# A change to a kernel

A Trainium2 kernel in Tile. Each change is traced through the code before it is run; then its result is given, and at the end why.

## The reference

~~~python
import numpy as np
import jax
import jax.numpy as jnp
def _softmax(x, axis=-1):
    return jax.nn.softmax(x, axis=axis)
def _gelu(x):
    return jax.nn.gelu(x, approximate=True)
def _silu(x):
    return jax.nn.silu(x)
def _sigmoid(x):
    return jax.nn.sigmoid(x)
def _layernorm(x, axis=-1, eps=1e-05):
    m = jnp.mean(x, axis=axis, keepdims=True)
    v = jnp.var(x, axis=axis, keepdims=True)
    return (x - m) / jnp.sqrt(v + eps)
def _scatter_add(tgt, idx, src, axis=0):
    return tgt.at[idx].add(src)
def _segment_sum(src, seg, n):
    return jax.ops.segment_sum(src, seg, n)
kernel_name = 'mk_gnn_resnorm_d1_gnn_r8_b32963'
def setup_inputs(seed: int=0):
    np.random.seed(seed)
    _w = jnp.asarray
    def _rec_inputs():
        import jax
        import jax.numpy as jnp
        _gk = jax.random.key(seed)
        x = -0.000202 + 1 * jax.random.normal(jax.random.fold_in(_gk, 1), (6250, 128), jnp.float32)
        src = jax.random.randint(jax.random.fold_in(_gk, 2), (100000,), 0, 6250, jnp.int32)
        dst = jax.random.randint(jax.random.fold_in(_gk, 3), (100000,), 0, 6250, jnp.int32)
        _o = jnp.argsort(dst, stable=True)
        src = src[_o]
        dst = dst[_o]
        edge_attr_4 = 0.000714719 + 1.00021 * jax.random.normal(jax.random.fold_in(_gk, 11), (100000, 4), jnp.float32)
        return (x, src, dst, edge_attr_4)
    x, src, dst, edge_attr_4 = _rec_inputs()
    def _L0_gnn_setup():
        import jax, jax.numpy as jnp
        import numpy as np
        N = 6250
        E = 100000
        H = 128
        ED = 4
        def layer_norm(x, g, b, eps=1e-05):
            mu = jnp.mean(x, axis=-1, keepdims=True)
            var = jnp.mean(jnp.square(x - mu), axis=-1, keepdims=True)
            return (x - mu) * jax.lax.rsqrt(var + eps) * g + b
        key = jax.random.key(seed)
        ks = jax.random.split(key, 12)
        def lin(k, fan_in, fan_out):
            bound = 1.0 / np.sqrt(fan_in)
            kw, kb = jax.random.split(k)
            W = jax.random.uniform(kw, (fan_in, fan_out), minval=-bound, maxval=bound, dtype=jnp.float32)
            b = jax.random.uniform(kb, (fan_out,), minval=-bound, maxval=bound, dtype=jnp.float32)
            return (W, b)
        node_features = jax.random.normal(ks[0], (N, H), dtype=jnp.float32)
        edge_index = jax.random.randint(ks[1], (2, E), 0, N, dtype=jnp.int32)
        edge_features = jax.random.normal(ks[2], (E, ED), dtype=jnp.float32)
        mW1, mb1 = lin(ks[3], 2 * H + ED, H)
        mW2, mb2 = lin(ks[4], H, H)
        uW1, ub1 = lin(ks[5], 2 * H, H)
        uW2, ub2 = lin(ks[6], H, H)
        ln_g = jnp.ones((H,), dtype=jnp.float32)
        ln_b = jnp.zeros((H,), dtype=jnp.float32)
        return {'node_features': node_features, 'edge_features': edge_features, 'mW1': mW1, 'mb1': mb1, 'mW2': mW2, 'mb2': mb2, 'uW1': uW1, 'ub1': ub1, 'uW2': uW2, 'ub2': ub2, 'ln_g': ln_g, 'ln_b': ln_b, 'edge_index': edge_index}
    _L0_gnn_all = _L0_gnn_setup()
    _L0_gnn_in = {k: v for k, v in _L0_gnn_all.items() if k in ('mW1', 'mb1', 'mW2', 'mb2', 'uW1', 'ub1', 'uW2', 'ub2', 'ln_g', 'ln_b')}
    del _L0_gnn_all
    return {'x': x, 'src': src, 'dst': dst, 'edge_attr_4': edge_attr_4, 'L0_gnn_mW1': _L0_gnn_in['mW1'], 'L0_gnn_mb1': _L0_gnn_in['mb1'], 'L0_gnn_mW2': _L0_gnn_in['mW2'], 'L0_gnn_mb2': _L0_gnn_in['mb2'], 'L0_gnn_uW1': _L0_gnn_in['uW1'], 'L0_gnn_ub1': _L0_gnn_in['ub1'], 'L0_gnn_uW2': _L0_gnn_in['uW2'], 'L0_gnn_ub2': _L0_gnn_in['ub2'], 'L0_gnn_ln_g': _L0_gnn_in['ln_g'], 'L0_gnn_ln_b': _L0_gnn_in['ln_b']}
def reference(x, src, dst, edge_attr_4, L0_gnn_mW1, L0_gnn_mb1, L0_gnn_mW2, L0_gnn_mb2, L0_gnn_uW1, L0_gnn_ub1, L0_gnn_uW2, L0_gnn_ub2, L0_gnn_ln_g, L0_gnn_ln_b):
    import jax
    import jax.numpy as jnp
    def _L0_gnn_ref(node_features, edge_features, mW1, mb1, mW2, mb2, uW1, ub1, uW2, ub2, ln_g, ln_b, edge_index):
        import jax, jax.numpy as jnp
        import numpy as np
        N = 6250
        E = 100000
        H = 128
        ED = 4
        def layer_norm(x, g, b, eps=1e-05):
            mu = jnp.mean(x, axis=-1, keepdims=True)
            var = jnp.mean(jnp.square(x - mu), axis=-1, keepdims=True)
            return (x - mu) * jax.lax.rsqrt(var + eps) * g + b
        src = edge_index[0]
        dst = edge_index[1]
        msg_in = jnp.concatenate([node_features[src], node_features[dst], edge_features], axis=1)
        h = jax.nn.silu(msg_in @ mW1 + mb1)
        messages = h @ mW2 + mb2
        aggregated = jax.ops.segment_sum(messages, dst, num_segments=N)
        upd_in = jnp.concatenate([node_features, aggregated], axis=1)
        u = jax.nn.silu(upd_in @ uW1 + ub1)
        updated = u @ uW2 + ub2
        return layer_norm(node_features + updated, ln_g, ln_b)
    edge_index = jnp.stack([src, dst])
    x = _layernorm(x + _L0_gnn_ref(x, edge_attr_4, L0_gnn_mW1, L0_gnn_mb1, L0_gnn_mW2, L0_gnn_mb2, L0_gnn_uW1, L0_gnn_ub1, L0_gnn_uW2, L0_gnn_ub2, L0_gnn_ln_g, L0_gnn_ln_b, edge_index), axis=-1)
    return x
~~~

## The kernel

This version passes the check below. Parts that the changes do not touch are left out, as marked.

~~~python
from contextlib import ExitStack
from bisect import bisect_right
from math import ceil, floor, prod, sqrt
import concourse.bass as bass
import concourse.tile as tile
from concourse import mybir
from concourse.masks import make_identity
from concourse._compat import with_exitstack
F32 = mybir.dt.float32
I32 = mybir.dt.int32
F16 = mybir.dt.float16
BF16 = mybir.dt.bfloat16
# ... lines 13 to 18 left out
P = 128
EPS = 1e-5
IN_RANGE = "indices of nodes, which the reference takes to be in range"
# ... lines 22 to 40 left out
):
    nc = tc.nc
    N, H = x.shape
    E, ED = edge_attr.shape
    assert H == P and mW1.shape[0] == 2 * H + ED
    NT = -(-N // P)
    NP = NT * P
    G = 8
    GE = G * P
    NG = -(-E // GE)
    assert NG <= P
    W = 80
# ... lines 53 to 57 left out
    KA = 9 * ED
    K1 = KB + KA
    RB = 2
    AHEAD = 4
    LEAD = 3
    PACE = 3.5
    NEAR = 2.5
    RAW = 5
    NM = 4
    NST = 3
    NC = 10
    EC = E // NC
    EQ = 80
    EJ = EC // EQ
    TI = -(-E // P)
    SQ = 112
    SK = NG * G // SQ
    assert NG % RB == 0 and EC * NC == E and EJ * EQ == EC and SQ * SK == NG * G
    BN = 4
    batches = [(BN * k, BN) for k in range(NT // BN - 1)]
    rest_t = NT - BN * len(batches)
    batches += [(NT - rest_t, rest_t - 2), (NT - 2, 2)]
# ... lines 80 to 86 stand in the diff
    GR = 4
    C = GE // GR
    GT = C // P
    R = QN * GR
    RS = -(-R // 32) * 32
    SORTED = 8
    S0 = 96
# ... lines 94 to 104 stand in the diff
    assert RS <= P and W <= S0 and S0 + G * ED == P and listed[RAW] == RAW
    def turn_of(g):
        return listed.index(g)
    def stage_of(g):
        return next((j for j, l in enumerate(listed) if l >= g), len(listed))
    def pair_stage(k):
        return turn_of(k - 1)
    def b_stage(k):
        return stage_of(G * k - G // 2) - ROWS - 1
    def made_for(g):
        stage = pair_stage(g - by_sort[g] % 2) - ROWS if g in by_sort else turn_of(g) - LEAD - 2
        return max(k for k in range(NB) if k < 2 or b_stage(k) < stage)
    def end_of(k):
        return min(sum(n for _, n in batches[: k + 1]) * P, N)
    assert all(end_of(made_for(g)) >= min(N, g * GE * N // E + W + 60) for g in range(NG))
    def ahead(g, n):
        i = listed.index(g) + n
        return listed[i] if i < len(listed) else NG
    def window(b, quarter):
        def edge(node, sign):
            q = node * GE / N
            return q + sign * (sqrt(16 * max(q - q * q / GE, 0.0) + SLACK) + 1.5)
        lo = max(floor(edge(b * P, -1)), quarter * QB)
        hi = min(ceil(edge(min(b * P + P - 1, N - 1), 1)) + 1, quarter * QB + QB)
        return lo, hi
    consts = ctx.enter_context(tc.tile_pool(name="consts", bufs=1))
    dram = ctx.enter_context(tc.tile_pool(name="dram", bufs=1, space=DRAM))
    def groups(n, g):
        return [(i, min(g, n - i)) for i in range(0, n, g)]
    def tiles_of(g):
        return min(G, TI - g * G)
    def batch_of(g):
        return next(k for k in range(NB) if g <= last[k])
    def bcast(name, row):
        t = consts.tile([P, H], F32, name=name)
# ... lines 140 to 142 left out
    def counted(ins, to, share=1.0):
        work_at.append(work_at[-1] + share * max(P, prod(to.shape[1:])))
        product_at.append(ins)
    def matmul(to, *operands, share=1.0, **flags):
        counted(nc.tensor.matmul(to, *operands, **flags), to, share)
    def transpose(to, *operands):
        counted(nc.tensor.transpose(to, *operands), to)
    edges = ExitStack()
    edges.enter_context(tc.manual_schedule())
    kept = edges.enter_context(tc.tile_pool(name="kept", bufs=1))
    gath = edges.enter_context(tc.tile_pool(name="gath", bufs=AHEAD + 2))
    work = edges.enter_context(tc.tile_pool(name="edge", bufs=2))
    node = edges.enter_context(tc.tile_pool(name="node", bufs=2))
    ps = edges.enter_context(tc.tile_pool(name="edge_ps", bufs=2, space=PSUM))
    ps1 = edges.enter_context(tc.tile_pool(name="one_ps", bufs=1, space=PSUM))
    start = ExitStack()
    first = start.enter_context(tc.tile_pool(name="first", bufs=1, side="right"))
    GH = G // 2
    def half_bank():
        return ps.tile([P, GH, P], F32, name="pre", bufs=3)
# ... lines 163 to 166 left out
    def bank():
        return ps1.tile([P, BN, P], F32, name="pn", bufs=2)
# ... lines 169 to 172 left out
    w1 = consts.tile([P, 2, H], F32, name="w1")
# ... lines 174 to 184 left out
    def load_first(k):
# ... lines 186 to 188 left out
        else:
            load_x(eng, k, first, name="xf", bufs=NX)
# ... lines 191 to 196 left out
    ident = consts.tile([P, P], F32, name="ident")
# ... lines 198 to 202 left out
    src_i = consts.tile([P, NG, G], I32, name="src_i")
# ... lines 204 to 211 left out
    sd = dram.tile([4, QN * GE], F16, name="sd")
    xt_d = dram.tile([NB, P, BN * P], F32, name="xt_d")
    near_d = dram.tile([NG, GE], F16, name="near_d")
    ea_d = dram.tile([3 * ED, NG * GE], BF16, name="ea_d")
# ... lines 216 to 246 left out
    dst_l = first.tile([P, GE], I32, name="dst_l")
    full, rest = divmod(E, GE)
    low = full // 32 * 32
    if rest:
        nc.vector.memset(dst_l[low:NG], N)
    nc.sync.dma_start(dst_l[:low], dst[: low * GE].rearrange("(p j) -> p j", j=GE))
    for k in range(low, full):
        nc.sync.dma_start(
            dst_l[k : k + 1], dst[k * GE : (k + 1) * GE].rearrange("(o j) -> o j", o=1)
        )
    if rest:
        nc.sync.dma_start(
            dst_l[full : full + 1, :rest], dst[full * GE :].rearrange("(o j) -> o j", o=1)
        )
    dst_t, dst_l = dst_l, dst_l[:NG]
    w_row = ps1.tile([P, W], F32, name="w_row")
    A = kept.tile([P, NT, H], F32, name="A")
    nc.vector.tensor_copy(w_row, w_row_i)
    p_rows = consts.tile([P, G], F32, name="p_rows")
    nc.vector.tensor_copy(p_rows, p_row_i)
    p_col = p_rows[:, 0:1]
    p_less = consts.tile([P, G], F32, name="p_less")
    nc.vector.tensor_scalar(p_less, p_row_i, -1.0, None, op0=OP.mult)
    part_i = first.tile([P, 1], I32, name="part_i")
# ... lines 271 to 277 stand in the diff
    zero = consts.tile([P, 1], F32, name="zero")
    nc.vector.memset(zero, 0.0)
    third_i = first.tile([P, 1], I32, name="third_i")
    nc.vector.tensor_scalar(third_i, p_row_i[:, 0:1], 43.0, None, op0=OP.mult)
    nc.vector.tensor_scalar(third_i, third_i, 7, None, op0=OP.logical_shift_right)
    third = consts.tile([P, 1], F32, name="third")
    nc.vector.tensor_copy(third, third_i)
    rel = consts.tile([P, NG, G], F32, name="rel")
    base_p = consts.tile([P, NG], F32, name="base_p")
    base_i = consts.tile([1, NG], I32, name="base_i")
    quarter_i = consts.tile([1, NG, GR], I32, name="quarter_i")
    off_i = consts.tile([1, NG], I32, name="off_i")
    bad_i = consts.tile([1, 1], I32, name="bad_i")
    rel_s = consts.tile([P, QN, G], F32, name="rel_s")
    apart = first.tile([R, 1], F32, name="apart")
    def to_row(col, n):
        pt = narrow()
        transpose(pt[0:1, :n], col, ident[:n, :n])
        return pt[0:1, :n]
    parts = {}
    def halves():
        return bank().rearrange("p i f -> p (i f)"), selected()
    def lists_1():
        base_c = first.tile([NG, 1], F32, name="base_c")
        nc.vector.tensor_copy(base_c, dst_l[:, 0:1])
        rel_t = first.tile([P, GE], F32, name="rel_n")
        rel_n = rel_t[:NG]
        nc.vector.tensor_scalar(rel_n, dst_l, base_c, None, op0=OP.subtract)
        rel_h = first.tile([P, GE], F16, name="rel_h")
# ... lines 307 to 309 left out
        nc.vector.tensor_tensor(
            by_quarter(rel_h[:NG]), by_quarter(rel_n),
            by_quarter(rel_n)[:, :, 0:1].to_broadcast([NG, GR, QB]), op=OP.subtract,
# ... lines 313 to 325 left out
                    sum(n for _, n in batches[: k + 1]) * P - W,
                )
    def lists_2():
        n = G // 2
        to = rel.rearrange("c g i -> c i g")
        for h, pt in enumerate(halves()):
            for i in range(n):
                at = (h * n + i) * P
                transpose(
                    pt[:, i * NG : (i + 1) * NG], parts["rel_n"][:, at : at + P], ident[:NG, :NG]
                )
            nc.vector.tensor_copy(
                to[:, h * n : h * n + n, :], pt[:, : n * NG].rearrange("c (i g) -> c i g", g=NG)
            )
        base_f = first.tile([1, NG], F32, name="base_f")
        nc.vector.tensor_copy(base_f, to_row(parts["base_c"], NG))
        quarter_f = first.tile([1, NG, GR], F32, name="quarter_f")
        pt = narrow()
        for u in range(GR):
            transpose(pt[0:1, u * NG : u * NG + NG], parts["begin"][:, u : u + 1], ident[:NG, :NG])
        nc.vector.tensor_copy(quarter_f, pt[0:1, : GR * NG].rearrange("o (r g) -> o g r", r=GR))
        parts.update(base_f=base_f, quarter_f=quarter_f)
# ... lines 348 to 354 stand in the diff
        nc.vector.tensor_sub(off, base_f, off)
        nc.vector.tensor_scalar(off_i, off, 0.0, float(AW - W), op0=OP.max, op1=OP.min)
        lim = first.tile([1, NG], F32, name="lim")
        nc.vector.tensor_copy(lim, ceil_i[:, G // 2 : G // 2 + NG])
        nc.vector.tensor_tensor(base_i, base_f, lim, op=OP.min)
        top = first.tile([1, NG], F32, name="top")
        nc.vector.tensor_scalar(top, lim, float(W - WQ), None, op0=OP.add)
        top_q = top[:, :, None].to_broadcast([1, NG, GR])
        quarter_f = parts["quarter_f"]
        low_f = first.tile([1, NG, GR], F32, name="low_f")
        nc.vector.tensor_tensor(low_f, quarter_f, top_q, op=OP.min)
        nc.vector.tensor_scalar(quarter_i, low_f, 3.0, None, op0=OP.mult)
        nc.vector.tensor_sub(quarter_f, quarter_f, low_f)
        parts.update(off=off, lim=lim)
    def rest_of_sources():
        src_n = parts["src_n"] = first.tile([SQ, SK, P], F32, name="src_n")
        nc.vector.tensor_copy(src_n[:, : SK - 1], src_l[:, 1:])
        k0 = 1
        for n, pt in zip((4, SK - 5), halves()):
            for k in range(n):
                transpose(pt[:, k * SQ : (k + 1) * SQ], src_n[:, k0 - 1 + k, :], ident[:SQ, :SQ])
            nc.vector.tensor_copy(src_s[:, k0 * SQ : (k0 + n) * SQ], pt[:, : n * SQ])
# ... lines 377 to 393 left out
    def check_3():
        off, lim = parts["off"], parts["lim"]
        worst = parts["worst"] = first.tile([1, 6], F32, name="worst")
        nc.vector.tensor_reduce(
            worst[:, 5:6], parts["quarter_f"].rearrange("o g r -> o (g r)"), AX.X, OP.max
        )
        nc.vector.tensor_reduce(worst[:, 1:2], off, AX.X, OP.min)
        nc.vector.tensor_scalar(worst[:, 1:2], worst[:, 1:2], -1.0, None, op0=OP.mult)
        nc.vector.tensor_reduce(worst[:, 2:3], off, AX.X, OP.max)
        nc.vector.tensor_scalar(worst[:, 2:3], worst[:, 2:3], float(W - AW), None, op0=OP.add)
        nc.vector.tensor_sub(lim, parts["base_f"], lim)
        nc.vector.tensor_reduce(worst[:, 3:4], lim, AX.X, OP.max)
    def check_4():
        worst = parts["worst"]
        nc.vector.tensor_reduce(worst[:, 4:5], to_row(apart, R), AX.X, OP.max)
        nc.vector.tensor_scalar(worst[:, 4:5], worst[:, 4:5], -SLACK, None, op0=OP.add)
        nc.vector.tensor_reduce(worst[:, 0:1], to_row(parts["far"][:, 0:1], NG), AX.X, OP.max)
        nc.vector.tensor_reduce(worst[:, 0:1], worst, AX.X, OP.max)
        nc.vector.tensor_scalar(bad_i, worst[:, 0:1], 0.0, None, op0=OP.is_gt)
    turn = edges.enter_context(tc.tile_pool(name="turn", bufs=1))
    ea_l = {}
    def attributes(c):
        t = turn.tile([EQ, EJ * ED], F32, name="ea_l")
        chunk = edge_attr[c * EC : (c + 1) * EC]
# ... lines 418 to 436 stand in the diff
    def by_node(t):
        return t[:NP].rearrange("(i p) f -> p i f", p=P)
    def turned_x(k, pt, pool, **kw):
        n = batches[k][1]
        for i in range(n):
            transpose(pt[:, i, :], xs[k][:, i, :], ident)
        xT[k] = pool.tile([P, BN * P], F32, **kw)
        nc.scalar.copy(xT[k][:, : n * P], pt[:, :n, :].rearrange("p i f -> p (i f)"))
    def product(k, part, pm):
        n = batches[k][1]
        for i in range(n):
            matmul(
                pm[:, i, :], xT[k][:, i * P : (i + 1) * P], w1[:, part, :], start=True, stop=True
            )
    b_f, b_p = {}, {}
    def make_b(k):
        i0, n = batches[k]
        pm = bank()
        product(k, 1, pm)
        tb = b_f[k] = turn.tile([P, BN, H], F32, name="tb")
        b_p[k] = turn.tile([P, BN, 3, H], BF16, name="tp")
        nc.vector.tensor_add(tb[:, :n], pm[:, :n], b1[:, None, :].to_broadcast([P, n, H]))
        nc.sync.dma_start(by_node(tab_b)[:, i0 : i0 + n, :], tb[:, :n])
    def part_b(k, step):
        i0, n = batches[k]
        f, p = b_f[k][:, :n], b_p[k][:, :n]
        if step in (0, 2):
            nc.scalar.copy(p[:, :, step // 2], f)
        if step == 1:
            nc.vector.tensor_sub(f, f, p[:, :, 0])
        if step == 3:
            nc.vector.tensor_sub(p[:, :, 2], f, p[:, :, 1])
            to = tab_p[: 3 * NP].rearrange("(i p s) f -> p i s f", p=P, s=3)
            nc.sync.dma_start(
                to[:, i0 : i0 + n].rearrange("p i s f -> p i (s f)"),
# ... lines 472 to 479 left out
    def turned_first(k):
# ... lines 481 to 483 left out
        else:
            turned_x(k, pt, first, name="xT", bufs=2)
# ... lines 486 to 505 left out
    for k in range(NM):
        mv.append(consts.tile([P, GR, H], BF16, name=f"mv{k}"))
    wa_f = first.tile([ED, H], F32, name="wa_f")
    wa_p = first.tile([ED, 3, 3, H], BF16, name="wa_p")
    def fill_weights(step):
        if step == 0:
            nc.sync.dma_start(wa_f, mW1[2 * H :])
            return
        for k in range(3):
            nc.vector.tensor_copy(wa_p[:, k], wa_f[:, None, :].to_broadcast([ED, 3, H]))
            if k < 2:
                nc.vector.tensor_sub(wa_f, wa_f, wa_p[:, k, 0])
        nc.sync.dma_start(
            w_d.rearrange("(a d) f -> d a f", d=ED), wa_p.rearrange("d j i f -> d (j i) f")
# ... lines 520 to 523 left out
    def fill_ends():
# ... lines 525 to 530 left out
        nc.sync.dma_start(ea_d[:, E:], none[: 3 * ED, : NG * GE - E])
    w2 = consts.tile([P, H], F32, name="w2")
    u1 = consts.tile([P, 2, H], F32, name="u1")
    u2 = consts.tile([P, H], F32, name="u2")
    mb2_row = consts.tile([1, H], F32, name="mb2_row")
    mb2_col = consts.tile([P, 1], F32, name="mb2_col")
    ub1_col = consts.tile([P, 1], F32, name="ub1_col")
    wc = consts.tile([P, H], F32, name="wc")
    bc_row = consts.tile([1, H], F32, name="bc_row")
    ub2_rows = consts.tile([P, H], BF16, name="ub2_rows")
    ones_16 = consts.tile([P, P], BF16, name="ones_16")
# ... lines 542 to 557 left out
    def merged():
# ... lines 559 to 561 left out
        nc.scalar.copy(w2t, pt[:, :H])
        pw = narrow()
        matmul(pw[:, :H], w2t, u1[:, 1, :], start=True, stop=True)
        nc.scalar.copy(wc, pw[:, :H])
        pb = narrow()
        matmul(pb[0:1, :H], mb2_col, u1[:, 1, :], start=True, stop=True)
        nc.scalar.copy(bc_row, pb[0:1, :H])
        rows = late.pop("rows")
        part = first.tile([96, H], BF16, name="ub2_part")
        nc.scalar.copy(ub2_rows[0:1], rows[0:1])
        nc.scalar.copy(part, rows)
        nc.vector.tensor_sub(rows, rows, part)
        nc.scalar.copy(ub2_rows[32:33], rows[32:33])
        nc.scalar.copy(part, rows)
# ... lines 576 to 579 left out
    for k in range(NST):
        stbuf.append(consts.tile([P, GE], BF16, name=f"st{k}"))
# ... lines 582 to 590 left out
    def numbers(of, eng, top):
        return nc.values_load_multi_w_load_instructions(
            of,
# ... lines 594 to 603 left out
    def load(g):
# ... lines 605 to 609 left out
        for u, at in enumerate(numbers(quarter_i[0:1, g], ENG.SP, 3 * NP)):
            nc.sync.dma_start(mv[turn_of(g) % NM][:KB, u], tab_p[bass.ds(at, KB), :])
        for k in range(KB, K1, 3 * ED):
            nc.sync.dma_start(
                stbuf[turn_of(g) % NST][k : k + 3 * ED], ea_d[:, g * GE : (g + 1) * GE]
            )
    oh, pre, xg, h_s = {}, {}, {}, {}
    def matrices(g):
# ... lines 618 to 620 left out
        nc.vector.tensor_scalar(
            stbuf[turn_of(g) % NST][:KB], near.pop(g), third[:KB], None, op0=OP.is_equal
# ... lines 623 to 630 left out
    def turned_rows(g):
        ga = rows.pop(g)
        xg[g] = first.tile([P, G, P], F32, name="xg", bufs=2)
        for h in range(2):
# ... lines 635 to 637 left out
            nc.scalar.copy(xg[g][:, cut_of(h, G)], px)
    def before_rows(g):
# ... lines 640 to 644 left out
        for i in range(tiles_of(g)):
            if i % GH == 0:
                pre[g].append(half_bank())
            to = pre[g][-1][:, i % GH, :]
            matmul(
                to, st[:, i, :], mv[turn_of(g) % NM][:, i // GT], start=True, stop=not raw, share=1 / 4
            )
            if raw:
                matmul(to, xg[g][:, i, :], w1[:, 0, :], start=False, stop=True)
        xg.pop(g, None)
    def hidden(g):
# ... lines 656 to 659 left out
        p = pre.pop(g)
        s = rows.pop(g) if g >= RAW else None
        for k, half in enumerate(p):
            i = cut_of(k, n)
            of = half[:, : i.stop - i.start]
            if s is not None:
                nc.vector.tensor_add(s[:, i], s[:, i], of)
                of = s[:, i]
            nc.scalar.activation(h[:, i], of, AF.Silu)
    def counted_of(t):
        return t[:, P : P + 2 * W].rearrange("p (a w) -> p a w", a=2)
    def counts(o, n, to):
        ones_of = o.rearrange("p i w -> p (i w)").bitcast(BF16)
        ones_of = ones_of.rearrange("p (i w s) -> p i w s", i=G, s=2)[:, :, :W, 1]
        for i in range(0, n, 2):
            matmul(
                to, ones_16, ones_of[:, i : i + 2], start=i == 0, stop=i + 2 >= n, share=1 / 4
            )
    def sums(g):
        n = tiles_of(g)
        h, o = h_s.pop(g) if g in h_s else hbuf[turn_of(g) % 2], oh.pop(g)
# ... lines 681 to 694 left out
    def open_batch(k):
# ... lines 696 to 698 left out
        if k:
            width = batches[k - 1][1] * P
            c0 = AW - width
            nc.scalar.copy(acc[k][:, :c0], acc[k - 1][:, width:])
            nc.scalar.copy(deg[k][:, :c0], deg[k - 1][:, width:])
        nc.scalar.copy(acc[k][:, c0:], zero.to_broadcast([P, AW - c0]))
        nc.scalar.copy(deg[k][:, c0:], zero[0:1].to_broadcast([1, AW - c0]))
    def count(g, pt):
        to = deg[batch_of(g)][:, bass.ds(offs[g], W)]
        for a in range(2):
            nc.vector.tensor_add(to, to, counted_of(pt)[0:1, a])
    def add(g, pt):
        k = batch_of(g)
        to = acc[k][:, bass.ds(offs[g], W)]
        nc.vector.tensor_add(to, to, pt[:, :W])
# ... lines 714 to 717 left out
    var = consts.tile([P, 2 * BN, 2], F32, name="var")
    nc.vector.memset(var, 1.0)
    pu, uT, y_sb, z_sb = {}, {}, {}, {}
    def moments(to, v, n):
        for i in range(n):
            st = node.tile([P, 6], F32, name="bn")
            nc.vector.bn_stats(st, v[:, i, :])
            nc.vector.bn_aggr(to[:, i, :], st)
    def node_x(k):
        n = batches[k][1]
        pu[k] = (bank().rearrange("p i f -> p (i f)") if k < NB - 1 else selected())[:, : n * P]
        matmul(pu[k], u1[:, 0, :], xT.pop(k)[:, : n * P], start=True, stop=False)
    def node_u(k):
# ... lines 731 to 733 left out
        p = pu.pop(k)
# ... lines 735 to 737 left out
        uT[k] = node.tile([P, BN, P], F32, name="uT", bufs=1)
        nc.scalar.activation(uT[k][:, :n].rearrange("p i f -> p (i f)"), p, AF.Silu, bias=ub1_col)
    def node_y(k):
        n = batches[k][1]
        u = uT.pop(k)
        py = bank()
# ... lines 744 to 749 left out
        y_sb[k] = node.tile([P, BN, H], F32, name="y", bufs=1)
# ... lines 751 to 760 left out
    def inverse(lo, hi, k=None):
        r = node.tile([P, 2, 2 * BN], F32, name="r")
        nc.scalar.activation(r[:, 0, lo:hi], var[:, lo:hi, 1], AF.Sqrt, bias=eps)
# ... lines 764 to 775 left out
    def scaled(to, v, r, lo, n):
        for i in range(n):
            nc.scalar.activation(
                to[:, i, :],
                v[:, i, :],
                AF.Identity,
                bias=r[:, 1, lo + i : lo + i + 1],
                scale=r[:, 0, lo + i : lo + i + 1],
            )
    def node_z(k, r):
        n = batches[k][1]
        y, z = y_sb.pop(k), z_sb[k]
# ... lines 788 to 792 left out
    def node_o(k, r):
        i0, n = batches[k]
        o = node.tile([P, BN, H], F32, name="o")
        scaled(o, z_sb.pop(k), r, BN, n)
# ... lines 797 to 802 left out
    def node_stage(j):
        for k in range(NB - 2):
            u = stage_of(last[k] + 1)
# ... lines 806 to 814 left out
        for k in range(2, NB):
            w = batches[k][1] * P
            if j == b_stage(k) - 1:
                xT[k] = node.tile([P, BN * P], F32, name="xB", bufs=1)
# ... lines 819 to 821 left out
            for step in (1, 3):
                if j == b_stage(k) + (step + 1) // 2:
                    part_b(k, step)
            if j == (stage_of(last[k] + 1) if k < NB - 2 else turn_of(last[k])) - 2:
# ... lines 826 to 828 left out
    def turned_lists():
        pt = selected()
        for f, of in enumerate((src_i, rel)):
            picked = first.tile([P, QN, G], F32, name="picked")
            nc.vector.tensor_copy(
                picked.rearrange("c (a u) i -> c a (u i)", u=2),
                of[:, Q0 : Q0 + QN // 2 * QD, :].rearrange("c (a u) i -> c a (u i)", u=QD)[
# ... lines 836 to 838 left out
            for u in range(GT):
                at = f * C + u * P
                transpose(
                    pt[:R, at : at + P],
# ... lines 843 to 846 left out
    def sort_steps():
        LR = GR.bit_length() - 1
        LC = C.bit_length() - 1
# ... lines 850 to 856 left out
        def cut(t, d, u, turn=False):
            v = t.rearrange("p (a x b) -> p a x b", x=2, b=1 << d)[:, :, u]
            return v[:, :, ::-1] if turn else v
        def make():
            pt = turned_lists()
            nc.vector.tensor_scalar(
                pos_i, pos_i, GE * P - 1, None, op0=OP.bitwise_and
# ... lines 864 to 874 left out
            nc.vector.tensor_scalar(src_q, pt[:R, :C], float(GE), None, op0=OP.add)
# ... lines 876 to 884 left out
        at = [0]
        def stage(d, turn, last):
            of = keys[:, at[0]]
            at[0] = 1 - at[0]
            to = natural if last else keys[:, at[0]]
            for u, op in ((0, OP.min), (1, OP.max)):
                nc.vector.tensor_tensor(cut(to, d, u), cut(of, d, 0), cut(of, d, 1, turn), op=op)
        def signed(s):
            nc.vector.tensor_scalar(natural, natural, sign[:, s : s + 1], None, op0=OP.mult)
        def across(x, turn):
            other = rel_q
            nc.vector.stream_shuffle(whole_q, whole, [p ^ x for p in range(32)])
            nc.vector.scalar_tensor_tensor(
                natural, other[:, ::-1] if turn else other, -1.0, natural, op0=OP.mult, op1=OP.max
            )
        def plain():
            nc.vector.tensor_scalar(keys[:, at[0]], natural, sign[:, 0:1], None, op0=OP.mult)
        todo = [make]
        for level in range(1, 11):
            if level > LC:
# ... lines 905 to 908 left out
                for x, turn, k in plan:
                    todo.append(lambda c=k if s is None else LR + k: signed(c))
                    s = k
                    todo.append(lambda x=x, turn=turn: across(x, turn))
                todo.append(plain)
            top = min(level, LC) - 1
            for d in range(top, -1, -1):
                turn = level <= LC and d == top and d > 0
                last = level >= LC and d == 0
                todo.append(lambda d=d, turn=turn, last=last: stage(d, turn, last))
        def spread():
            k = natural.bitcast(I32)
            U = dst_t[:R, : 4 * C].rearrange("r (f c) -> r f c", f=4)
            for f, (by, mask) in enumerate(((18, GE - 1), (10, P - 1), (7, G - 1), (0, P - 1))):
# ... lines 923 to 925 left out
            V = parts["rel_t"][:R].bitcast(F16)[:, : 4 * C].rearrange("r (f c) -> r f c", f=4)
# ... lines 927 to 937 left out
        def distance():
            nc.vector.tensor_scalar(
                node_i, natural.bitcast(I32), 18, None, op0=OP.logical_shift_right
            )
            q = keys[:, 0]
            nc.vector.tensor_scalar(
                q, node_i, -float(GE), GE / N, op0=OP.add, op1=OP.mult
            )
            d = natural
            nc.vector.scalar_tensor_tensor(
                d, pos_i, -1.0 / P, q, op0=OP.mult, op1=OP.add
            )
            nc.vector.tensor_mul(d, d, d)
            s = rel_i.bitcast(F32)
            nc.vector.tensor_scalar(s, q, 16.0 / GE, -16.0, op0=OP.mult, op1=OP.add)
            nc.vector.tensor_mul(s, s, q)
            nc.vector.tensor_add(d, d, s)
            nc.vector.tensor_reduce(apart, d, AX.X, OP.max)
        return todo + [check_1, check_2, spread, distance, check_3, check_4], turned_back
    sel = []
    def prepare():
        pool = edges.enter_context(tc.tile_pool(name="sel", bufs=1, side="right"))
# ... lines 960 to 966 stand in the diff
        }
        t["st"] = [pool.tile([P, HB], F32, name=f"st_s{k}") for k in range(2)]
        t["mv"] = [pool.tile([P, H], F32, name=f"mv_s{k}") for k in range(2)]
        t["at"] = [pool.tile([P, P], F32, name=f"at_s{k}") for k in range(2)]
        for m in t["st"]:
            nc.vector.memset(m[S0 - 32 : S0], 0.0)
        for m in t["mv"]:
            nc.vector.memset(m[S0 - 32 : S0], 0.0)
        for m in t["at"]:
            nc.vector.memset(m[:, :S0], 0.0)
        t["low"] = pool.tile([P, NT, H], BF16, name="A_low")
        t["first"] = pool.tile([P, AC + 1, 2, H], BF16, name="A_high")
        for i in range(G):
            for m in t["mv"]:
                nc.sync.dma_start(m[S0 + ED * i : S0 + ED * i + ED], mW1[2 * H :])
        sel.append(t)
    now = {}
    A_16 = A.rearrange("p i f -> p (i f)").bitcast(BF16).rearrange("p (i s f) -> p i s f", s=2, f=H)
    def parts_of(b):
        t = sel[0]
        upper = t["first"][:, b] if b < AC + 1 else A_16[:, b - AC - 1]
# ... lines 988 to 993 left out
    def split_high(c):
        a, upper, _ = piece(c)
        nc.scalar.copy(upper[:, :, 0], a)
    def split_middle(c):
        a, upper, _ = piece(c)
        nc.vector.tensor_sub(a, a, upper[:, :, 0])
        nc.scalar.copy(upper[:, :, 1], a)
# ... lines 1001 to 1003 left out
    def load_part(k, u):
        t = sel[0]
        q = by_sort[k]
        of = sd[:, q * GE : (q + 2) * GE].rearrange("f (g r c) -> f g r c", g=2, r=GR)[:, :, u, :]
        sc = now["sc", u] = t["sc"]()
        ar = now["ar", u] = t["ar"]()
        for f in range(2):
            nc.sync.dma_start(
                sc[:, f], of[f].rearrange("(o g) c -> o g c", o=1).to_broadcast([P, 2, QB])
            )
        nc.sync.dma_start(
            ar[:W], of[3].rearrange("(o g) c -> o g c", o=1).to_broadcast([W, 2, QB])
        )
        nc.sync.dma_start(
            ar[S0:], of[2].rearrange("(o g) c -> o g c", o=1).to_broadcast([P - S0, 2, QB])
        )
    def load_attributes(k):
        for v in range(2):
            nc.sync.dma_start(
                sel[0]["at"][v][:, S0:],
                edge_attr[(k + v) * GE : (k + v + 1) * GE].rearrange("(c a) d -> c (a d)", a=G),
            )
    def load_rows(k):
        for v, at in enumerate(numbers(base_i[0:1, k : k + 2], ENG.SP, NP)):
            need_offs(k + v)
            nc.sync.dma_start(sel[0]["mv"][v][:W], tab_b[bass.ds(at, W), :])
    def sorted_matrices(k, u):
        t = sel[0]
        nc.vector.tensor_scalar(
            t["st"][u % 2][:W], now["ar", u][:W].rearrange("p g c -> p (g c)"), p_col[:W], None,
            op0=OP.is_equal,
        )
        Oc = now["Oc", u] = t["Oc"]()
        nc.vector.tensor_scalar(
            Oc, now["sc", u][:, 1].rearrange("p g c -> p (g c)"), p_col, None, op0=OP.is_equal
        )
    def picks(u):
        key = now.pop(("sc", u))[:, 0].rearrange("p g c -> p (g c)")
        for part_r in range(2):
            O = sel[0]["O"]()
            for j in range(G // 2):
                r = part_r * (G // 2) + j
                if j < 2:
                    nc.vector.tensor_scalar(
                        O[:, j], key, p_rows[:, r : r + 1], None, op0=OP.is_equal
# ... lines 1049 to 1055 stand in the diff
    def attribute_part(u):
        t = sel[0]
        px = now["px", u] = bank().rearrange("p i f -> p (i f)")
        Oc = now.pop(("Oc", u))
        for v in range(2):
            cols = slice(v * QB, (v + 1) * QB)
            matmul(px[:, cols], t["at"][v], Oc[:, cols], start=True, stop=True)
    def attribute_rest(u):
        t = sel[0]
        px = now.pop(("px", u))
        nc.vector.scalar_tensor_tensor(
            t["st"][u % 2][S0:], now.pop(("ar", u))[S0:].rearrange("p g c -> p (g c)"),
            part[S0:], px[S0:], op0=OP.is_equal, op1=OP.mult,
        )
    def selections(u):
        t = sel[0]
        po = now["po", u] = selected()
        todo = []
        for v in range(2):
            cols = slice(v * QB, (v + 1) * QB)
            todo.append((po[:, cols], t["mv"][v], t["st"][u % 2][:, cols], 1.0))
        to = po.rearrange("p (g c) -> p g c", g=2)
        for part_r in range(2):
            O = now.pop(("O", u, part_r)).rearrange("p r (g c) -> p r g c", g=2)
            r0 = part_r * (G // 2)
            for b in range(NT):
                if r0 <= b % G < r0 + G // 2:
                    lo, hi = window(b, u)
                    if lo < hi:
                        cols = slice(lo - u * QB, hi - u * QB)
                        for a in parts_of(b):
                            todo.append((to[:, :, cols], a, O[:, b % G - r0, :, cols], 1 / 3))
        return todo
    def select(part_of):
        lo, hi = sum(shares[:part_of]), sum(shares[: part_of + 1])
        for u in range(GR):
            x, y = max(lo, u), min(hi, u + 1)
            if y - x > 1e-6:
# ... lines 1094 to 1097 left out
                for i in range(round((x - u) * n), round((y - u) * n)):
                    to, a, of, share = todo[i]
                    matmul(to, a, of, start=i == 0, stop=i == n - 1, share=share)
                if y > u + 1 - 1e-6:
                    sorted_hidden(u)
    def sorted_hidden(u):
        now["hT", u] = sel[0]["hT"]()
        nc.scalar.activation(now["hT", u], now.pop(("po", u)), AF.Silu)
    def turned_hidden(k, u):
# ... lines 1107 to 1111 left out
        hT = now.pop(("hT", u))
        for i in range(BN):
            transpose(px[:, i, :], hT[:, i * P : (i + 1) * P], ident)
        nc.scalar.copy(
# ... lines 1116 to 1134 left out
    def parts_ahead(j):
        for k in range(2, NB):
            for step in (0, 2):
                if j == b_stage(k) + 1 + step // 2:
                    part_b(k, step)
    def sorted_ahead(j):
        for k, u in units_at(j, load_at):
            load_part(k, u)
        for k in pair_at(j, ROWS):
            load_rows(k)
    def sorted_early(j):
        for k, u in units_at(j, match_at):
            sorted_matrices(k, u)
        for k, u in units_at(j, turn_at):
            turned_hidden(k, u)
        for _, u in units_at(j, part_at):
            attribute_part(u)
        slot(j, 0)
    def sorted_middle(j):
        for _, u in units_at(j, part_at):
            attribute_rest(u)
        for _, u in units_at(j, pick_at):
# ... lines 1157 to 1162 left out
    def sorted_late(j):
# ... lines 1164 to 1166 left out
        for k in pair_at(j, ATTR):
            load_attributes(k)
    def tables():
        steps = []
        def b_first(k):
            make_b(k)
            destinations(k)
        stages = [lists_1, lists_2, lists_3, rest_of_sources]
        def parts_first(*steps):
            for k, step in steps:
                part_b(k, step)
        stages += [lambda: b_first(0), lambda: parts_first((0, 0), (0, 1))]
        beside = [
            lambda: parts_first((0, 2), (0, 3)),
            lambda: b_first(1),
            lambda: parts_first((1, 0), (1, 1)),
            lambda: parts_first((1, 2), (1, 3)),
        ]
        turned_first(0)
        for k in range(NB):
            if k + 1 < NB:
                turned_first(k + 1)
                if 2 + NX <= k + 1 + NX < NB:
                    load_first(k + 1 + NX)
            make_a(k)
            for step in fills[2 * k : 2 * k + 2]:
                step()
# ... lines 1194 to 1200 stand in the diff
                if not steps:
                    steps, turned_back = sort_steps()
                beside.pop(0)()
                for step in steps[:3]:
                    step()
                steps = steps[3:]
        return steps, turned_back
    todo, turned_back = tables()
    tables_end = work_at[-1]
    open_batch(0)
    for g in range(2):
        load(g)
        matrices(g)
    load(2)
    for g in range(2):
        turned_rows(g)
    before_rows(0)
    hidden(0)
    for j, g in enumerate(listed):
        begun[g] = work_at[-1]
        if g == 2:
            weights()
        if g == 5:
            merged()
        if g == SORTED:
            turned_back()
            start.close()
            prepare()
        pieces = [g - SORTED] if 0 <= g - SORTED < 4 else []
# ... lines 1230 to 1240 stand in the diff
            fetch(ahead(g, AHEAD))
        if g + 2 < RAW:
            turned_rows(g + 2)
        load(ahead(g, LEAD))
        matrices(ahead(g, 2))
        for c in pieces:
            split_middle(c)
        if g < SORTED:
            n = -(-len(todo) // (SORTED - g))
            for step in todo[:n]:
                step()
            todo = todo[n:]
        if g == last[NB - 2] + 1:
            node_y(NB - 2)
        before_rows(ahead(g, 1))
        sorted_early(j)
        if g == last[NB - 2] + 1:
            r = inverse(0, 2 * BN, NB - 2)
            node_z(NB - 2, r)
            node_o(NB - 3, r)
        hidden(ahead(g, 1))
        if g == NG - 1:
            with_b(NB - 1)
            node_x(NB - 1)
        sorted_middle(j)
        for c in pieces:
            split_low(c)
        made = all_sums(j, g)
        slot(j, 1)
# ... lines 1270 to 1275 stand in the diff
    k = NB - 1
    n = batches[k][1]
    node_u(k)
    junk = node.tile([P, 1], F32, name="junk", bufs=1)
    nc.scalar.activation(junk, eps, AF.Sqrt)
    node_y(k)
    r = inverse(0, BN + batches[k - 1][1], k)
    node_z(k, r)
    node_o(k - 1, r)
    node_o(k, inverse(BN, BN + n))
    knots = [g for g in listed if g <= Q0 + 1 or g - 1 in by_sort or g > max(by_sort)]
    turns = [turn_of(g) for g in knots]
    for ins, g, i in paced:
        t = turn_of(g) + i / G
        t -= (PACE if g < NG - 2 else PACE - 1) + NEAR * max(0.0, 1 - (t - RAW - 1) / (2 * RAW))
        if g < RAW:
            until = tables_end * (G * g + i - 2) / (RAW * G - 2)
        else:
            k = bisect_right(turns, t) - 1
            share = (t - turns[k]) / (turns[k + 1] - turns[k])
            until = begun[knots[k]] + share * (begun[knots[k + 1]] - begun[knots[k]])
# ... lines 1297 to 1304 left out
    def update(pool, acc, deg, x_sb, xT):
        with ExitStack() as nodes:
            keep = nodes.enter_context(tc.tile_pool(name=f"keep{pool}", bufs=1))
            work = nodes.enter_context(tc.tile_pool(name=f"node{pool}", bufs=2))
            ps = nodes.enter_context(tc.tile_pool(name=f"node_ps{pool}", bufs=2, space=PSUM))
# ... lines 1310 to 1316 left out
            for i0, n in groups(NT, BG):
# ... lines 1318 to 1329 left out
                nc.scalar.activation(
                    uT[:, :n].rearrange("p i f -> p (i f)"), ps_u[:, : n * P], AF.Silu, bias=ub1_col
# ... lines 1332 to 1342 left out
            def inv_std(m, n):
                r = work.tile([P, 2, n], F32, name="r")
                nc.scalar.activation(r[:, 0, :], m[:, :, 1], AF.Sqrt, bias=eps)
# ... lines 1346 to 1360 left out
            for i0, n in groups(NT, BO):
# ... lines 1362 to 1367 left out
                for i in range(n):
                    nc.scalar.activation(
# ... lines 1370 to 1372 left out
                        bias=r[:, 1, i : i + 1],
                        scale=r[:, 0, i : i + 1],
# ... lines 1375 to 1382 left out
                for i in range(n):
                    nc.scalar.activation(
# ... lines 1385 to 1387 left out
                        bias=rz[:, 1, i : i + 1],
                        scale=rz[:, 0, i : i + 1],
                    )
                store(o, i0, n)
    bad = nc.values_load(bad_i[0:1, 0:1], min_val=0, max_val=1,
                         skip_runtime_bounds_check_because="the result of a comparison")
    with tc.If(bad > 0):
        with tc.tile_pool(name="all", bufs=1) as whole:
# ... lines 1396 to 1402 left out
            general(
                tc, tab_a, tab_b, src_i, rel, base_p, ea_d, p_col, ident, mW1, acc_all, deg_all
            )
            xT_all = whole.tile([P, NP], F32, name="xT_all")
            with tc.tile_pool(name="turned", bufs=2, space=PSUM) as turned:
# ... lines 1408 to 1412 left out
def general(tc, tab_a, tab_b, src_i, rel, base_p, ea_d, p_col, ident, mW1, acc, deg):
    nc = tc.nc
    NP, H = tab_a.shape
    _, NG, G = src_i.shape
    ED = ea_d.shape[0] // 3
    GE = G * P
# ... lines 1419 to 1421 left out
    with ExitStack() as es:
        dram = es.enter_context(tc.tile_pool(name="g_dram", bufs=1, space=DRAM))
        keep = es.enter_context(tc.tile_pool(name="g_keep", bufs=1))
        ps = es.enter_context(tc.tile_pool(name="g_ps", bufs=1, space=PSUM))
# ... lines 1426 to 1436 left out
        we = keep.tile([ED, H], F32, name="we")
# ... lines 1438 to 1447 left out
        with tc.For_i(0, NG, 1) as g:
# ... lines 1449 to 1454 left out
            ea_g = keep.tile([ED, GE], F32, name="ea_g")
            ea_p = keep.tile([ED, 3, GE], BF16, name="ea_p")
            nc.sync.dma_start(
                ea_p, ea_d[:, bass.ds(g * GE, GE)].rearrange("(s d) e -> d s e", d=ED)
            )
            nc.vector.tensor_tensor(ea_g, ea_p[:, 0], ea_p[:, 1], op=OP.add)
            nc.vector.tensor_tensor(ea_g, ea_g, ea_p[:, 2], op=OP.add)
# ... lines 1462 to 1486 left out
                before = keep.tile([P, P], F32, name="before")
# ... lines 1488 to 1544 left out
~~~

## The check

Each version is built for the chip and then run in the instruction-level simulator with its race detector on. The run must end, and the outputs must be finite and agree with the reference within bounds. A version can fail by a data race, a semaphore race, a deadlock, NaN or inf, wrong values, a read of memory that it has not written, or a refusal by the build. The simulator fills memory that was never written with NaN and refuses most reads of bytes that still belong to an earlier tile. Tile gives a tile its slot at its first write; tiles of one tag take their slots in the order in which the code first writes them, while other ready work may be reordered; a deadlock over slots is found when the kernel is built.

## Change 1, to the kernel above

~~~diff
--- before.py
+++ after.py
@@ -80,7 +80,7 @@
     NB = len(batches)
     last = [G * k + G for k in range(NB - 2)] + [NG - 4, NG - 1]
     assert rest_t == 5 and last[NB - 3] == NG - 10
-    Q0, QD, QN = 18, 8, 20
+    Q0, QD, QN = 18, 7, 22
     firsts = [Q0 + QD * q for q in range(QN // 2)]
     by_sort = {k + u: 2 * q + u for q, k in enumerate(firsts) for u in range(2)}
     listed = [g for g in range(NG) if g not in by_sort]
@@ -94,11 +94,11 @@
     HB = GE // 2
     QB = GE // GR
     SPAN = QD - 2
-    shares = (0.3, 0.3, 0.4, 0.25, 0.375, 0.375, 0.35, 0.3, 0.35, 0.35, 0.35, 0.3)
+    shares = (0.3, 0.35, 0.35, 0.45, 0.55, 0.5, 0.5, 0.35, 0.35, 0.3)
     assert len(shares) == 2 * SPAN and abs(sum(shares) - GR) < 1e-6
-    load_at, match_at, pick_at = (9, 8, 6, 5), (8, 7, 5, 4), (8, 6, 5, 3)
-    part_at, turn_at = (7, 6, 4, 3), (4, 3, 1, 0)
-    ROWS, ATTR = 7, 8
+    load_at, match_at, pick_at = (8, 6, 5, 4), (7, 5, 4, 3), (7, 5, 4, 3)
+    part_at, turn_at = (6, 4, 3, 2), (3, 2, 1, 0)
+    ROWS, ATTR = 6, 7
     SLACK = 400.0
     AC = NT // 4
     LISTS = 3
@@ -271,7 +271,9 @@
     nc.vector.tensor_scalar(part_i, p_row_i[:, 0:1], 2, None, op0=OP.logical_shift_right)
     part = consts.tile([P, 1], F32, name="part")
     nc.vector.tensor_scalar(part, part_i, -float(S0 // ED), None, op0=OP.add)
-    ones = consts.tile([P, P], F32, name="ones")
+    one_row = first.tile([1, P], F32, name="one_row")
+    nc.vector.memset(one_row, 1.0)
+    ones = consts.tile([P, 1], F32, name="ones")
     nc.vector.memset(ones, 1.0)
     eps = consts.tile([P, 1], F32, name="eps")
     nc.vector.memset(eps, EPS)
@@ -348,7 +350,7 @@
     def lists_3():
         base_f = parts["base_f"]
         p_b = narrow()
-        matmul(p_b[:, :NG], ones[0:1, :], base_f, start=True, stop=True)
+        matmul(p_b[:, :NG], one_row, base_f, start=True, stop=True)
         nc.vector.tensor_scalar(base_p, p_b[:, :NG], p_col, None, op0=OP.add)
         off = first.tile([1, NG], F32, name="off")
         nc.vector.tensor_copy(off, floor_i)
@@ -418,19 +420,22 @@
         nc.sync.dma_start(t, chunk.rearrange("(q j) d -> q (j d)", q=EQ))
         ea_l[c] = t
     ea_p = {}
-    def attribute_high(c):
-        ea_p[c] = turn.tile([EQ, 3, ED, EJ], BF16, name="ea_p")
+    def attribute_row_part(c, step):
         of = ea_l[c].rearrange("q (j d) -> q d j", d=ED)
-        nc.scalar.copy(ea_p[c][:, 0], of)
-        nc.vector.tensor_sub(of, of, ea_p[c][:, 0])
-    def attribute_low(c):
-        of = ea_l.pop(c).rearrange("q (j d) -> q d j", d=ED)
-        nc.scalar.copy(ea_p[c][:, 1], of)
-        nc.vector.tensor_sub(ea_p[c][:, 2], of, ea_p[c][:, 1])
-    def attribute_rows(c):
-        t = ea_p.pop(c).rearrange("q i d j -> q (i d) j")
-        to = ea_d[:, c * EC : (c + 1) * EC]
-        nc.sync.dma_start(to.rearrange("a (q j) -> q a j", q=EQ), t)
+        if step == 0:
+            ea_p[c] = turn.tile([EQ, 3, ED, EJ], BF16, name="ea_p")
+        t = ea_p[c]
+        if step in (0, 2):
+            nc.scalar.copy(t[:, step // 2], of)
+        if step == 1:
+            nc.vector.tensor_sub(of, of, t[:, 0])
+        if step == 3:
+            nc.vector.tensor_sub(t[:, 2], of, t[:, 1])
+        if step == 4:
+            to = ea_d[:, c * EC : (c + 1) * EC]
+            nc.sync.dma_start(
+                to.rearrange("a (q j) -> q a j", q=EQ), t.rearrange("q i d j -> q (i d) j")
+            )
     def destinations(g):
         near[g] = work.tile([P, GE], F16, name="near")[:KB]
         nc.sync.dma_start(near[g], near_d[g : g + 1].to_broadcast([KB, GE]))
@@ -960,7 +965,7 @@
         t = {
             "O": lambda: pool.tile([P, G // 2, HB], BF16, name="O", bufs=4),
             "sc": lambda: pool.tile([P, 2, 2, QB], F16, name="sc", bufs=2),
-            "ar": lambda: pool.tile([P, 2, QB], F16, name="ar", bufs=2),
+            "ar": lambda: pool.tile([P, 2, QB], F16, name="ar", bufs=3),
             "Oc": lambda: pool.tile([P, HB], F32, name="Oc", bufs=2),
             "h": lambda: pool.tile([P, 2, G, H], F32, name="h_s"),
             "hT": lambda: pool.tile([P, HB], F32, name="hT"),
@@ -1049,7 +1054,7 @@
                     )
                 else:
                     nc.scalar.activation(O[:, j], key, AF.Square, bias=p_less[:, r : r + 1])
-            nc.scalar.activation(O[:, 2:], O[:, 2:], AF.Relu, bias=ones[:, 0:1], scale=-1.0)
+            nc.scalar.activation(O[:, 2:], O[:, 2:], AF.Relu, bias=ones, scale=-1.0)
             now["O", u, part_r] = O
     def selected():
         return ps1.tile([P, HB], F32, name="po")
@@ -1194,7 +1199,8 @@
             if k == 4:
                 attributes(0)
             if 6 <= k < 9:
-                (attribute_high, attribute_low, attribute_rows)[k - 6](0)
+                for step in ((0, 1), (2, 3), (4,))[k - 6]:
+                    attribute_row_part(0, step)
             if k >= LISTS and k - LISTS < len(stages):
                 stages[k - LISTS]()
             elif k >= LISTS:
@@ -1230,11 +1236,11 @@
         for c in pieces:
             split_high(c)
         for c in range(1, NC):
-            at = stage_of(max(1, c * EC // GE - 9))
+            at = stage_of(max(1, c * EC // GE - 10))
             if j == at:
                 attributes(c)
             if at < j < at + 4:
-                (attribute_high, attribute_low, attribute_rows)[j - at - 1](c)
+                attribute_row_part(c, (0, 1, 3)[j - at - 1])
         parts_ahead(j)
         sorted_ahead(j)
         if g + AHEAD >= RAW:
@@ -1270,6 +1276,10 @@
         for k, pt in made:
             add(k, pt)
         sorted_late(j)
+        for c in range(1, NC):
+            at = stage_of(max(1, c * EC // GE - 10))
+            if at + 1 < j < at + 4:
+                attribute_row_part(c, (2, 4)[j - at - 2])
         node_stage(j)
         if g == last[NB - 2]:
             node_u(NB - 2)
~~~

### Trace

1. The hunks in order.
- `QD, QN = 7, 22`: the sorted pairs, `listed`, `R` = 88 (was 80), `SPAN` = 5, the widths of `sd`, `rel_s` and `picked`.
- `shares`, `load_at`, `match_at`, `pick_at`, `part_at`, `turn_at`, `ROWS`, `ATTR`: the stages of the sorted units, and through `ROWS` also `b_stage`.
- `one_row` [1,128] in `first`; `ones` shrinks to [128,1].
- `lists_3`: the stationary operand becomes `one_row`.
- `attribute_row_part(c, step)` replaces three functions; `ea_l`, `ea_p` (one buffer each) and the DRAM tile `ea_d`.
- `ar` bufs 2 to 3; `bias=ones`.
- `tables()` runs steps (0,1), (2,3), (4,) for chunk 0.
- The main loop starts chunk c at `- 10` instead of `- 9`; steps 0, 1, 3 run early in a stage, and steps 2, 4 after `sorted_late(j)`.

2. Constants. NT = 49, NG = 98, NB = 13. Pairs start at 18, 25, ..., 88, so 22 groups are sorted and `listed` holds 76. `pair_stage(18 + 7q)` = 17 + 5q, which agrees with `SPAN` = 5. The shares add up as 1.0 after three, 2.0 after five, 3.0 after seven and 4.0 after ten, so that assert holds. R = 88 leaves `RS` at 96, within P. The slice `of[:, Q0 : Q0 + QN // 2 * QD, :]` ends at 95, inside 98.

3. Does the `made_for` assert hold? A group needs 64g + 140 nodes. For the second of pair q that is 1356 + 448q, with `b_stage(k)` below 11 + 5q. q=0 needs k=2: 5 < 11. q=5 needs k=7: `stage_of(52)` = 42, minus 7 is 35 < 36, the tightest. q=7 needs k=8: 41 < 46. q=10 needs k=11: 57 < 61. A listed group needs `stage_of(8k-4)` at most its turn plus 1; for g=92, k=12 gives 63 < 65. The assert holds.

4. Do the units' buffers rotate? Relative to the pair's stage, loads are at -8, -6, -5, -4, with the next pair's first at -3. `sc` is last read by `picks` at -7, -5, -4, -3. The load at -4 reuses the slot freed at -5, so two suffice. `ar` lives until `attribute_rest` at -6, -4, -3, -2. At -4, units 1, 2 and 3 are live because the load precedes `attribute_rest`. That is three, and `bufs=3` covers it.

5. Does a selection read its `st` rows too early? Spreading ten shares over stages -5 to -1, unit 1 starts in slot 1 of -4. `attribute_rest` for it runs in `sorted_middle(j)` of -4, which stands before `slot(j, 1)`. Unit 0 ends in slot 0 of -4 and is turned at -3; the other turns are at -2, -1, 0, each after its unit. The body of `slot` is left out; this assignment fits both the old and the new tables.

6. The ones operands. `nc.vector.memset(one_row, 1.0)` writes the row before `lists_3`. `matmul(p_b[:, :NG], one_row, base_f, ...)` has K=1 on partition 0 for both operands. `bias=ones` is [P,1] with 128 partitions. Uses of a wider `ones` on left-out lines cannot be seen.

7. A pair may now straddle a batch: 32 is `last[3]` and 33 belongs to batch 4; 88 and 89 likewise. Whether `open_batch` runs before `add(33, pt)` depends on lines left out. It is not decided here.

8. Steps of one chunk. With `at` its stage, `(0, 1, 3)[j - at - 1]` gives step 0 at at+1, step 1 at at+2, step 3 at at+3, all early. After `sorted_late(j)`, `(2, 4)[j - at - 2]` gives step 2 at at+2 and step 4 at at+3. The chain 0, 1, 2, 3, 4 stays in program order. Chunk 0 has its five steps in `tables()`. `ea_l[c]` is no longer popped, which only keeps a Python reference.

9. Is `ea_d` written before `load` reads it? The only main-loop write is step 4, now at the end of stage at+3. The read is `stbuf[...] ... ea_d[:, g * GE : (g + 1) * GE]` in `load(ahead(g, LEAD))`, LEAD = 3, which stands earlier in the same stage body. So the first listed group that touches chunk c, at index i, needs i - 3 ≥ at + 4.
- c=1: first group 9, at=1, write in stage 4, read in stage 6. Fine.
- c=2: first listed group 20 at index 18; at=9, write 12, read 15. Fine.
- c=3: group 29 at index 25; `stage_of(19)` = 18, write 21, read 22. Fine by one stage.
- c=4: 39 is sorted, so group 41 at index 33; at=25, write 28, read 30. Fine.
- c=5: 50000 // 1024 = 48, so group 48 and `stage_of(38)`. The list runs 20–24 at 18–22, 27–31 at 23–27, 34–38 at 28–32, 41–45 at 33–37, 48 at 38. So at = 32, step 4 is at the end of stage 35, and `load(48)` is called in stage 35, since `listed[38]` is 48.

10. Does that read touch chunk 5? Group 48 covers columns 49152 to 50175. Chunk 5 begins at 50000, so columns 50000 to 50175 are read. `fill_ends` writes only `ea_d[:, E:]`, and chunk 4 ends at 49999. Nothing printed writes these 176 columns earlier. The load is traced before the store, so Tile makes the store wait for the load; it cannot make the load see the later data. The Trainium skill's DMA page gives a dependent DMA its order only through a wait on the earlier one's completion, and no earlier write exists here.

11. Did the old schedule avoid this? Rows were then written early in at+3, before `load`. With the old list, 39 was at index 33, so the write was in stage 36, and 48 was at index 40, so the read was in stage 37. The new late placement and denser pairs, with four sorted groups between 38 and 48, remove the margin.

12. The remaining chunks. c=6: group 58 at 46, at=38, write 41, read 43. c=7: group 69 at 53, at=46, write 49, read 50. c=8: group 78 at 60, at=53, write 56, read 57. c=9: group 87 at 67, at=59, write 62, read 64. All close; only chunk 5 is late.

13. Weighing. The batch question of step 7 stays open. The early read of `ea_d` for group 48 follows from printed lines and happens on every schedule. Those DRAM bytes were never written and hold the simulator's NaN fill, which would reach the group's matmul through `stbuf` if the read were not reported itself. The forecast is a read of never-written memory, with NaN as the other way it may be reported.

Verdict before the run: it reads memory that it has not written, or goes out of bounds (chance of passing: 5 in 100).

### Result

The version produced NaN or inf.

~~~text
NonfiniteError: ea_d_127 has 2112 nan elements, 17.1875%
~~~

## Trying a fix

Steps 9 and 10 found it: `load(48)` in stage 35 precedes chunk 5's step 4, so columns 50000 to 50175 are unwritten. The message fits: 176 columns times the 12 rows of `ea_d` is 2112, and 2112 of 12 times 1024 is 17.1875%.

~~~diff
--- before.py
+++ after.py
@@ -1237,5 +1237,5 @@
             split_high(c)
         for c in range(1, NC):
-            at = stage_of(max(1, c * EC // GE - 10))
+            at = stage_of(max(1, c * EC // GE - 11))
             if j == at:
                 attributes(c)
@@ -1278,5 +1278,5 @@
         sorted_late(j)
         for c in range(1, NC):
-            at = stage_of(max(1, c * EC // GE - 10))
+            at = stage_of(max(1, c * EC // GE - 11))
             if at + 1 < j < at + 4:
                 attribute_row_part(c, (2, 4)[j - at - 2])
~~~

Chunk 5 now starts at stage 31 and is stored in 34, before the load in 35. Chunks 1 to 9 store in stages 4, 11, 21, 27, 34, 41, 48, 56 and 61, against loads in 6, 15, 22, 30, 35, 43, 50, 57 and 64. Starts stay at least five stages apart, so one buffer each for `ea_l` and `ea_p` still rotates. No space is added. The straddling pairs of step 7 remain the main risk, though the build accepted them. Chance of passing: 86 in 100.

The patched version passed the check.

The run confirms that the early read was the only fault the check met; the patched version was not run on a chip. It cures the fault: chunk 5 is stored a stage before its first load. Chunks 2, 4, 7 and 9 also start one stage earlier, which they did not need. The two copies of the `- 11` formula must stay equal, and no printed assert ties them to `LEAD`.

## Why change 1 failed

The deciding rule is program order in the code: Tile gives a load an edge from the writes traced before it, so a load written ahead of the store cannot receive its data. The Trainium skill's DMA page likewise orders a dependent DMA only by a wait on the completion of an earlier one.

Before the change the rows were written early in their stage, ahead of `load`, and those of chunk 5 a stage before their first reader. A chip would be harmed too (not run): the DRAM tile would hold whatever was there, giving wrong attributes for 176 edges.

The trace in hindsight. Steps 9 and 10 decided it, and the cause is the real one. Step 13 put the never-written read first and NaN as "the other way it may be reported", and NaN is what the run showed. The stages of the other chunks and the old schedule's 36 and 37 agree with the code. Step 5 rested on a left-out body of `slot`, and steps 6 and 7 left doubts about unseen uses of `ones` and about `open_batch`. The patched version keeps those printed lines and passes, so the check met no fault there; step 7's order remains unseen.

To carry over. When a change moves a producer later within a loop stage or thins the list of turns, recompute for every chunk the stage of its write and of its first read. A lead counted in group numbers shrinks wherever skipped groups fall inside it.
